# A change to a kernel

A Trainium2 kernel in Tile for eight cores. Each change is traced through the code before it is run; then its result is given, and at the end why.

## The inputs

From the reference program:

~~~python
kernel_name = 'mk_conv_attn_hybrid_d2_conv_nchw128_cc7736'
~~~

The reference program's inputs, by name, type and shape, before any split over the cores:

~~~text
x: bfloat16 [32, 128, 32, 32]
L0_conv_weight: bfloat16 [128, 128, 3, 3]
L0_conv_bias: bfloat16 [128]
L1_attn_ln_weight: bfloat16 [128]
L1_attn_ln_bias: bfloat16 [128]
L1_ffn_router_w: bfloat16 [128, 8]
L1_ffn_router_b: bfloat16 [8]
L1_ffn_expert_w: bfloat16 [8, 128, 128]
L1_ffn_expert_b: bfloat16 [8, 128]
~~~

## The kernel

This version passes the check below.

~~~python
import math
from contextlib import nullcontext
from concourse import bass, mybir
from concourse.libnrt import CoreAddress, get_dma_mask_from_physical
from concourse.masks import make_identity
from concourse.replica_groups import logical_to_physical_core_id
ACTF = mybir.ActivationFunctionType
ALU = mybir.AluOpType
AX = mybir.AxisListType
F32 = mybir.dt.float32
BF16 = mybir.dt.bfloat16
LN2 = math.log(2.0)
PSB = {"S": 2, "pa": 3, "m": 1}
def input_shard_spec():
    return {"x": (("core_a", "core_b", "hbm"), None, None, None)}
def kernel(tc, ins, outs):
    nc = tc.nc
    PE, ACT, DVE, POOL, SP = nc.tensor, nc.scalar, nc.vector, nc.gpsimd, nc.sync
    NI = 4
    out = outs[0]
    out_v = out[:, :, :, :].rearrange("(r i) c h w -> i c r (h w)", i=NI)
    def bc(ap, shape):
        return ap.broadcast_to(shape)
    with (
        tc.sbuf_pool(name="const", bufs=1) as cp,
        tc.sbuf_pool(name="big", bufs=2) as bp,
        tc.sbuf_pool(name="mid", bufs=2) as mp,
        tc.sbuf_pool(name="small", bufs=3) as sp,
        tc.tile_pool(name="dram", bufs=4, space=bass.MemoryType.DRAM) as dp,
        tc.psum_pool(name="ps", bufs=1) as pp,
    ):
        ACT.preload_act_table_set("natural_log_exp_and_others")
        pid = SP.partition_id()
        xr = cp.tile([128, NI, 1024], BF16, name="xr")
        def load_x(i):
            SP.dma_start(out=xr[:, i, :], in_=ins["x"][i].rearrange("c h w -> c (h w)"))
        load_x(0)
        wf = cp.tile([128, 128, 9], BF16, name="wf")
        ACT.dma_start(out=wf[:], in_=ins["L0_conv_weight"][:, :, :, :].rearrange("f c i j -> f c (i j)"))
        ident = cp.tile([128, 128], BF16, name="ident")
        make_identity(nc, ident[:])
        grp = cp.tile([128, 128], F32, name="grp")
        POOL.memset(grp[:], 0.25)
        g3 = grp[:].rearrange("p (a b) -> p a b", b=4)
        POOL.affine_select(out=g3, in_=g3, compare_op=ALU.is_ge, fill=0.0, base=0, pattern=[[-4, 32], [0, 4]], channel_multiplier=1)
        POOL.affine_select(out=g3, in_=g3, compare_op=ALU.is_ge, fill=0.0, base=3, pattern=[[4, 32], [0, 4]], channel_multiplier=-1)
        cbias = {}
        for v in (1e-5, 18 * LN2, 1e-6):
            t = cp.tile([128, 1], F32, name="c%d" % len(cbias))
            POOL.memset(t[:], float(v))
            cbias[v] = t
        xps = []
        for k in range(2):
            t = cp.tile([128, 3, 34, 32], BF16, name="xp%d" % k)
            DVE.memset(t[:, :, 0, :], 0.0)
            DVE.memset(t[:, :, 33, :], 0.0)
            DVE.memset(t[:, 0, :, 0:1], 0.0)
            DVE.memset(t[:, 2, :, 31:32], 0.0)
            xps.append(t)
        rows = {}
        for nm, key, n in (("cb", "L0_conv_bias", 128), ("lw", "L1_attn_ln_weight", 128), ("lb", "L1_attn_ln_bias", 128), ("rb", "L1_ffn_router_b", 8)):
            t = cp.tile([128, n], BF16, name=nm)
            ACT.dma_start(out=t[:], in_=ins[key][:].unsqueeze(0).broadcast_to([128, n]))
            rows[nm] = t
        for i in range(1, NI):
            load_x(i)
        we = cp.tile([128, 8, 128], BF16, name="we")
        ACT.dma_start(out=we[:], in_=ins["L1_ffn_expert_w"][:, :, :].rearrange("e d c -> d e c"))
        rw = cp.tile([128, 8], BF16, name="rw")
        ACT.dma_start(out=rw[:], in_=ins["L1_ffn_router_w"][:, :])
        evs = [cp.tile([128, 7, 512], BF16, name="ev%d" % k)[:] for k in range(7)]
        evs.append(xr[:].rearrange("p (a i) (b f) -> p (a i b) f", i=NI, f=512)[:, 0:7, :])
        st = [dict(parts=[]) for _ in range(NI)]
        def group_norm(imgs, on_act):
            n, nm = len(imgs), imgs[0]
            mv = sp.tile([128, n, 2], F32, name="mv%d" % nm, bufs=1)
            for k, i in enumerate(imgs):
                if on_act:
                    if k:
                        yield
                    junk = mp.tile([128, 1024], BF16, name="junk", tag="xn", bufs=1)
                    with tc.issue_after(st[1]["gr"].ins) if k else nullcontext():
                        ACT.activation(junk[:], xr[:, i, :], ACTF.Identity, scale=1.0 / 1024, accum_out=mv[:, k, 0:1])
                        ACT.activation(junk[:], xr[:, i, :], ACTF.Square, scale=1.0 / 32, accum_out=mv[:, k, 1:2])
                else:
                    gs = sp.tile([128, 2, 6], F32, name="gs%d" % nm, bufs=1)
                    for h in range(2):
                        DVE.bn_stats(out=gs[:, h, :], in_=xr[:, i, 512 * h : 512 * h + 512])
                    DVE.bn_aggr(out=mv[:, k, :], in_=gs[:].rearrange("p a b -> p (a b)"))
                    DVE.scalar_tensor_tensor(out=mv[:, k, 1:2], in0=mv[:, k, 0:1], scalar=mv[:, k, 0:1], in1=mv[:, k, 1:2], op0=ALU.mult, op1=ALU.add)
            yield
            pg = pp.tile([128, n, 2], F32, name="pg", tag="m", bufs=1)
            st[nm]["pg"] = PE.matmul(pg[:].rearrange("p a b -> p (a b)"), grp[:], mv[:].rearrange("p a b -> p (a b)"))
            gm = sp.tile([128, n, 2], F32, name="gm%d" % nm, bufs=1)
            DVE.tensor_copy(out=gm[:], in_=pg[:])
            gv = sp.tile([128, n], F32, name="gv%d" % nm, bufs=1)
            DVE.tensor_tensor(out=gv[:], in0=gm[:, :, 0], in1=gm[:, :, 0], op=ALU.mult)
            DVE.tensor_tensor(out=gv[:], in0=gm[:, :, 1], in1=gv[:], op=ALU.subtract)
            gl = sp.tile([128, n], F32, name="gl%d" % nm, bufs=1)
            ACT.activation(gl[:], gv[:], ACTF.Ln, bias=cbias[1e-5][:])
            gr = sp.tile([128, n], F32, name="gr%d" % nm, bufs=1)
            st[nm]["gr"] = ACT.activation(gr[:], gl[:], ACTF.Exp, scale=-0.5)
            gb = sp.tile([128, n], F32, name="gb%d" % nm, bufs=1)
            DVE.scalar_tensor_tensor(out=gb[:], in0=gm[:, :, 0], scalar=-1.0, in1=gr[:], op0=ALU.mult, op1=ALU.mult)
            for k, i in enumerate(imgs):
                st[i].update(gsc=gr[:, k : k + 1], gbi=gb[:, k : k + 1])
        def ln_stats(src, n, pre):
            bs = sp.tile([128, n, 6], F32, name=pre + "bs")
            mv = sp.tile([128, n, 2], F32, name=pre + "mv")
            for b in range(n):
                DVE.bn_stats(out=bs[:, b, :], in_=src[:, b, :])
                DVE.bn_aggr(out=mv[:, b, :], in_=bs[:, b, :])
            return mv
        def rstd_of(mv, n, eps, pre):
            lv = sp.tile([128, n], F32, name=pre + "lv")
            ACT.activation(lv[:], mv[:, :, 1], ACTF.Ln, bias=cbias[eps][:])
            r = sp.tile([128, n], F32, name=pre + "r")
            ACT.activation(r[:], lv[:], ACTF.Exp, scale=-0.5)
            return r
        def a_conv(i):
            d = st[i]
            xp = xps[i % 2]
            x3 = xr[:, i, :].rearrange("p (h w) -> p h w", w=32)
            for eng, j, o0, i0, n in ((DVE, 1, 0, 0, 32), (DVE if i == 2 else POOL, 0, 1, 0, 31), (DVE, 2, 0, 1, 31)):
                d["xl" + eng.engine.name] = eng.tensor_scalar(out=xp[:, j, 1:33, o0 : o0 + n], in0=x3[:, :, i0 : i0 + n], scalar1=d["gsc"], scalar2=d["gbi"], op0=ALU.mult, op1=ALU.add)
            t = mp.tile([128, 8, 128], F32, name="t", bufs=4)
            bs = sp.tile([128, 8, 6], F32, name="abs")
            mv = sp.tile([128, 8, 2], F32, name="amv")
            d.update(t=t, mv=mv)
            for h in range(0, 8, 2):
                pc = pp.tile([128, 2, 128], F32, name="pc", tag="pa", bufs=3)
                for k in range(2):
                    b = h + k
                    PE.matmul(pc[:, k, :], xr[:, i, 128 * b : 128 * b + 128], ident[:], start=True, stop=False)
                    for tap in (1, 4, 7, 2, 5, 8, 0, 3, 6):
                        ti, tj = divmod(tap, 3)
                        PE.matmul(pc[:, k, :], xp[:, tj, 4 * b + ti : 4 * b + ti + 4, :].rearrange("p a b -> p (a b)"), w["wt"][:, tap, :], start=False, stop=(tap == 6))
                    if k == 0:
                        yield
                DVE.tensor_tensor(out=t[:, h : h + 2, :], in0=pc[:], in1=bc(rows["cb"][:].unsqueeze(1), [128, 2, 128]), op=ALU.add)
                for b in range(h, h + 2):
                    DVE.bn_stats(out=bs[:, b, :], in_=t[:, b, :])
                    DVE.bn_aggr(out=mv[:, b, :], in_=bs[:, b, :])
                yield
        def a_chain(i):
            d = st[i]
            t, mv = d["t"], d["mv"]
            lv = sp.tile([128, 2, 8], F32, name="alv")
            DVE.tensor_scalar(out=lv[:, 0, :], in0=mv[:, :, 1], scalar1=1e-5, scalar2=None, op0=ALU.add)
            DVE.scalar_tensor_tensor(out=lv[:, 1, :], in0=lv[:, 0, :], scalar=1e-24 / 128, in1=mv[:, :, 1], op0=ALU.mult, op1=ALU.max)
            lq = sp.tile([128, 2, 8], F32, name="alq")
            ACT.activation(lq[:], lv[:], ACTF.Ln, scale=2.0**36)
            rs = sp.tile([128, 2, 8], F32, name="ars")
            ACT.activation(rs[:], lq[:], ACTF.Exp, scale=-0.5, bias=cbias[18 * LN2][:])
            rstd, xs = rs[:, 0, :], rs[:, 1, :]
            nmu = sp.tile([128, 8], F32, name="nmu")
            DVE.tensor_scalar(out=nmu[:], in0=mv[:, :, 0], scalar1=-1.0, scalar2=None, op0=ALU.mult)
            xb = sp.tile([128, 8], F32, name="xb")
            DVE.tensor_tensor(out=xb[:], in0=nmu[:], in1=xs, op=ALU.mult)
            xn = mp.tile([128, 8, 128], BF16, name="xn", bufs=1)
            z = mp.tile([128, 8, 128], BF16, name="z")
            zab = mp.tile([128, 8, 2, 128], BF16, name="zab")
            nd = 8 if i == 2 else 5
            for b in range(nd, 8):
                ACT.activation(xn[:, b, :], t[:, b, :], ACTF.Identity, scale=xs[:, b : b + 1], bias=xb[:, b : b + 1])
            for b in range(nd):
                DVE.tensor_scalar(out=xn[:, b, :], in0=t[:, b, :], scalar1=mv[:, b, 0:1], scalar2=xs[:, b : b + 1], op0=ALU.subtract, op1=ALU.mult)
            nM = sp.tile([128, 8], F32, name="nM")
            DVE.tensor_tensor(out=nM[:], in0=xs, in1=xs, op=ALU.mult)
            DVE.scalar_tensor_tensor(out=nM[:], in0=nM[:], scalar=-2.0, in1=mv[:, :, 1], op0=ALU.mult, op1=ALU.mult)
            eM = sp.tile([128, 2, 8], F32, name="eM")
            ACT.activation(eM[:, 0, :], nM[:], ACTF.Exp, scale=-1.0)
            ACT.activation(eM[:, 1, :], nM[:], ACTF.Exp, scale=1.0)
            rA = sp.tile([128, 8], F32, name="rA")
            d["rA"] = DVE.tensor_tensor(out=rA[:], in0=rstd, in1=eM[:, 0, :], op=ALU.mult)
            for b in range(8):
                POOL.tensor_scalar(out=z[:, b, :], in0=t[:, b, :], scalar1=nmu[:, b : b + 1], scalar2=rstd[:, b : b + 1], op0=ALU.add, op1=ALU.mult)
            for b in range(8):
                POOL.tensor_scalar(out=zab[:, b, 0, :], in0=t[:, b, :], scalar1=nmu[:, b : b + 1], scalar2=rA[:, b : b + 1], op0=ALU.add, op1=ALU.mult)
            POOL.tensor_tensor(out=t[:], in0=t[:], in1=bc(rows["lb"][:].unsqueeze(1), [128, 8, 128]), op=ALU.add)
            yield
            pt = pp.tile([128, 8, 128], BF16, name="pt", tag="S", bufs=2)
            for b in range(8):
                PE.transpose(pt[:, b, :], xn[:, b, :], ident[:])
            xnT = mp.tile([128, 1024], BF16, name="xnT")
            ACT.copy(xnT[:], pt[:].rearrange("p a b -> p (a b)"))
            d.update(xnT=xnT, nM=nM, eM=eM, z=z, zab=zab, tb=t)
        def stage_b(i):
            d = st[i]
            E = bp.tile([128, 8, 1024], BF16, name="E")
            rsum = sp.tile([128, 8], F32, name="rsum")
            ri = sp.tile([128, 8], F32, name="ri")
            xnT = d["xnT"]
            for m in range(8):
                ps = pp.tile([128, 1024], F32, name="ps", tag="S", bufs=2)
                for h in range(2):
                    PE.matmul(ps[:, 512 * h : 512 * h + 512], xnT[:, 128 * m : 128 * m + 128], xnT[:, 512 * h : 512 * h + 512])
                ACT.activation(E[:, m, :], ps[:], ACTF.Exp, scale=2.0 / 128, bias=d["nM"][:, m : m + 1], accum_out=rsum[:, m : m + 1])
                if m % 2 == 1:
                    DVE.reciprocal(out=ri[:, m - 1 : m + 1], in_=rsum[:, m - 1 : m + 1])
                    for b in (m - 1, m):
                        DVE.tensor_scalar(out=d["zab"][:, b, 1, :], in0=d["z"][:, b, :], scalar1=ri[:, b : b + 1], scalar2=-0.1, op0=ALU.mult, op1=ALU.mult)
                if m < 7:
                    yield
            sA = sp.tile([128, 8], F32, name="sA")
            DVE.scalar_tensor_tensor(out=sA[:], in0=ri[:], scalar=-0.1, in1=d["eM"][:, 1, :], op0=ALU.mult, op1=ALU.mult)
            d.update(E=E, sA=sA)
        def c_av(i, b0, n):
            d = st[i]
            E, z, zab, sA = d["E"], d["z"], d["zab"], d["sA"]
            u = mp.tile([128, n, 128], F32, name="u%d" % n, tag="u", bufs=2)
            y = mp.tile([128, n, 128], F32, name="y%d" % n, tag="y", bufs=2)
            bs = sp.tile([128, n, 6], F32, name="cbs%d" % n)
            mv = sp.tile([128, n, 2], F32, name="cmv%d" % n)
            for p in range(n // 2):
                pa = pp.tile([128, 2, 2, 128], F32, name="pa", tag="pa", bufs=3)
                for k in range(2):
                    q = 2 * p + k
                    nb = b0 + q
                    for m in range(8):
                        PE.matmul(pa[:, k].rearrange("p a b -> p (a b)"), E[:, m, 128 * nb : 128 * nb + 128], zab[:, m].rearrange("p a b -> p (a b)"), start=(m == 0), stop=False)
                    d["paN"] = PE.matmul(pa[:, k, 1, :], ident[:], z[:, nb, :], start=False, stop=True)
                    if k == 0:
                        yield
                for k in range(2):
                    q = 2 * p + k
                    ACT.activation(u[:, q, :], pa[:, k, 0, :], ACTF.Copy, scale=sA[:, b0 + q : b0 + q + 1])
                yl = DVE.tensor_tensor(out=y[:, 2 * p : 2 * p + 2, :], in0=pa[:, :, 1, :], in1=u[:, 2 * p : 2 * p + 2, :], op=ALU.add)
                for q in (2 * p, 2 * p + 1):
                    DVE.bn_stats(out=bs[:, q, :], in_=y[:, q, :])
                    DVE.bn_aggr(out=mv[:, q, :], in_=bs[:, q, :])
                if p < n // 2 - 1:
                    yield
            d["parts"].append(dict(b0=b0, n=n, y=y, mv=mv))
            d["yl"] = yl
        def c_chain(i, part, dma=True):
            d = st[i]
            pd = d["parts"][part]
            b0, n, y, mv = pd["b0"], pd["n"], pd["y"], pd["mv"]
            r2 = rstd_of(mv, n, 1e-6, "c%d" % n)
            nb2 = sp.tile([128, n], F32, name="nb2%d" % n)
            DVE.scalar_tensor_tensor(out=nb2[:], in0=mv[:, :, 0], scalar=-1.0, in1=r2[:], op0=ALU.mult, op1=ALU.mult)
            o = mp.tile([128, n, 128], BF16, name="o%d" % n, tag="o", bufs=2)
            t2b = mp.tile([128, n, 128], BF16, name="t2b%d" % n, tag="t2b", bufs=2)
            bs = sp.tile([128, n, 6], F32, name="ebs%d" % n)
            mv3 = sp.tile([128, n, 2], F32, name="emv%d" % n)
            nw = min(n, 4)
            stt = (i, part) in ((0, 0), (0, 1), (1, 0), (2, 0))
            if stt:
                yw = mp.tile([128, n, 128], F32, name="yw%d" % n, tag="u", bufs=2)
                for b in range(n):
                    DVE.scalar_tensor_tensor(out=yw[:, b, :], in0=y[:, b, :], scalar=mv[:, b, 0:1], in1=rows["lw"][:], op0=ALU.subtract, op1=ALU.mult)
                for b in range(n):
                    DVE.scalar_tensor_tensor(out=t2b[:, b, :], in0=yw[:, b, :], scalar=r2[:, b : b + 1], in1=d["tb"][:, b0 + b, :], op0=ALU.mult, op1=ALU.add)
                    DVE.bn_stats(out=bs[:, b, :], in_=t2b[:, b, :])
                    pd["cl"] = DVE.bn_aggr(out=mv3[:, b, :], in_=bs[:, b, :])
            for h in range(0 if stt else n // nw):
                sl = slice(nw * h, nw * h + nw)
                for b in range(nw * h, nw * h + nw):
                    ACT.activation(o[:, b, :], y[:, b, :], ACTF.Identity, scale=r2[:, b : b + 1], bias=nb2[:, b : b + 1])
                DVE.tensor_tensor(out=o[:, sl, :], in0=o[:, sl, :], in1=bc(rows["lw"][:].unsqueeze(1), [128, nw, 128]), op=ALU.mult)
                DVE.tensor_tensor(out=t2b[:, sl, :], in0=o[:, sl, :], in1=d["tb"][:, b0 + nw * h : b0 + nw * h + nw, :], op=ALU.add)
                for b in range(nw * h, nw * h + nw):
                    DVE.bn_stats(out=bs[:, b, :], in_=t2b[:, b, :])
                    pd["cl"] = DVE.bn_aggr(out=mv3[:, b, :], in_=bs[:, b, :])
            r3 = rstd_of(mv3, n, 1e-5, "e%d" % n)
            yield
            pt = pp.tile([128, n, 128], BF16, name="pt2", tag="m", bufs=1)
            for b in range(n):
                pd["pt"] = PE.transpose(pt[:, b, :], t2b[:, b, :], ident[:])
            t2T = mp.tile([128, n, 128], BF16, name="t2T%d" % n, tag="t2T", bufs=4)
            ACT.copy(t2T[:], pt[:])
            yield
            pl = pp.tile([128, n, 8], F32, name="pl", tag="m", bufs=1)
            for b in range(n):
                PE.matmul(pl[:, b, :], t2T[:, b, :], w["rwh"][:], start=True, stop=False)
                pd["pl"] = PE.matmul(pl[:, b, :], t2T[:, b, :], w["rwl"][:], start=False, stop=True)
            S8 = [128, n, 8]
            r3b = bc(r3[:].unsqueeze(2), S8)
            l = sp.tile(S8, F32, name="l%d" % n)
            DVE.tensor_tensor(out=l[:], in0=pl[:], in1=r3b, op=ALU.mult)
            DVE.tensor_tensor(out=l[:], in0=l[:], in1=bc(w["rbt"][:].unsqueeze(1), S8), op=ALU.add)
            mx = sp.tile(S8, F32, name="mx%d" % n)
            for b in range(n):
                DVE.max(out=mx[:, b, :], in_=l[:, b, :])
            dl = sp.tile([128, n, 9], F32, name="dl%d" % n)
            DVE.tensor_tensor(out=dl[:, :, 0:8], in0=l[:], in1=bc(mx[:, :, 0:1], S8), op=ALU.subtract)
            DVE.tensor_tensor(out=dl[:, :, 8:9], in0=mx[:, :, 1:2], in1=mx[:, :, 0:1], op=ALU.subtract)
            el = sp.tile([128, n, 9], F32, name="el%d" % n)
            ACT.activation(el[:], dl[:], ACTF.Exp)
            k1 = sp.tile(S8, F32, name="k1%d" % n)
            DVE.tensor_tensor(out=k1[:], in0=l[:], in1=bc(mx[:, :, 1:2], S8), op=ALU.is_ge)
            den = sp.tile([128, n, 1], F32, name="den%d" % n)
            DVE.tensor_scalar(out=den[:], in0=el[:, :, 8:9], scalar1=1.0, scalar2=None, op0=ALU.add)
            DVE.reciprocal(out=den[:], in_=den[:])
            DVE.tensor_tensor(out=k1[:], in0=k1[:], in1=el[:, :, 0:8], op=ALU.mult)
            g = sp.tile([128, 2, 8, 8], BF16, name="g%d" % n, bufs=2)
            if n < 8:
                POOL.memset(g[:], 0.0)
            DVE.tensor_tensor(out=k1[:], in0=k1[:], in1=bc(den[:], S8), op=ALU.mult)
            DVE.tensor_tensor(out=g[:, 0, :n, :], in0=k1[:], in1=r3b, op=ALU.mult)
            pd["gi"] = DVE.tensor_copy(out=g[:, 1, :n, :], in_=k1[:])
            pd.update(g=g, t2T=t2T, dma=dma)
            yield
            pgt = pp.tile([128, 128], BF16, name="pgt", tag="m", bufs=1)
            PE.transpose(pgt[:], g[:].rearrange("p a b e -> p (a b e)"), ident[:])
            gT = sp.tile([128, 128], BF16, name="gT")
            gl = DVE.tensor_copy(out=gT[:], in_=pgt[:])
            gbc = None
            if dma:
                gbc = bp.tile([128, 8, n, 128], BF16, name="gbc%d" % n, tag="gbc", bufs=4)
                gd = dp.tile([8, n, 128], BF16, name="gd%d" % n)
                SP.dma_start(out=gd[:, :, :].rearrange("e b t -> b e t"), in_=gT[0 : 8 * n, :])
                gl = SP.dma_start(out=gbc[:].rearrange("p a b t -> p (a b t)"), in_=gd[:, :, :].rearrange("e b t -> (e b t)").unsqueeze(0).broadcast_to([128, 8 * n * 128]))
            pd.update(gT=gT, gbc=gbc, gl=gl)
        def gather(i, ev, to, ob, k, last):
            if k == 0:
                gat["cm"] = tc.collective(replica_groups=[list(range(8))], shared_outs=list(ev), sems=last + 1, stream=i)
                gat["cc"] = gat["cm"].__enter__()
            cc = gat["cc"]
            for arm in tc.SwitchCoreId([mybir.EngineType.Pool], n=256):
                r = arm.logical % 8
                base = arm.logical - r
                phys = [logical_to_physical_core_id(base + c, arm.node_id_4) for c in range(8)]
                masks = [get_dma_mask_from_physical(phys[c], phys[0]) for c in range(8)]
                if r == 0:
                    if k == 0:
                        cc.wait_entry_barrier(synchronizes=list(ev))
                    cc.wait_inc(cc.sems[k], sum(bin(m).count("1") for m in masks[1:]), acquire=[to], expected_ns=4000)
                else:
                    dst = CoreAddress.from_physical(phys[0])
                    cc.remote_dma(to[:, r - 1, :], ob[:], remote_sem=cc.sems[k], pid=dst.pnc, routing_id=dst.rid, dma_engine_mask=masks[r])
            if k == last:
                gat["cm"].__exit__(None, None, None)
        def experts(pf, t2T, gT, zs, nb, b0, es):
            if 0 in es:
                PE.matmul(pf[:], ident[:], t2T, start=True, stop=False, skip_group_check=True)
                for k in range(nb):
                    PE.matmul(pf[:, 128 * k : 128 * k + 128], w["bsel"][:, b0 + k, :], gT[:], start=False, stop=False, skip_group_check=True)
            for e in es:
                PE.matmul(pf[:], w["wec"][:, e, :], zs[:, e, :], start=False, stop=(e == 7), skip_group_check=True)
        def send(i, part, b0, ob, N):
            ev = evs[2 * i : 2 * i + 2]
            to = ev[part][:, :, 128 * b0 : 128 * b0 + N]
            gather(i, ev, to, ob, part + (b0 > 0), 2 if i == 3 else 1)
            return to
        def put(i, c0, N, ob, ev):
            after = st[i + 1]["parts"][1 - i]["gl"] if i < 2 and (i, c0) != (0, 0) else st[1]["parts"][0]["gl"] if i == 0 else None
            with tc.issue_after(after.ins) if after else nullcontext(), tc.If(pid == 0):
                SP.dma_start(out=out_v[i][:, 0, c0 : c0 + N], in_=ob[:])
                SP.dma_start(out=out_v[i][:, 1:8, c0 : c0 + N], in_=ev)
        def stage_d(i, part, after, npool):
            pd = st[i]["parts"][part]
            N = 512
            if pd["gbc"] is None:
                g = pd["g"]
                pd["gbc"] = bp.tile([128, 8, 4, 128], BF16, name="gbcp", tag="gbc", bufs=4)
                for e in range(0, 8, 2):
                    pb = pp.tile([128, 2, 4, 128], F32, name="pbd", tag="S", bufs=2)
                    for c in range(2):
                        for b in range(4):
                            PE.matmul(pb[:, c, b, :], bc(g[:, 0, b, e + c : e + c + 1], [128, 128]), ident[:])
                    for c in range(2):
                        ACT.copy(pd["gbc"][:, e + c], pb[:, c])
                yield
            gb = pd["gbc"][:].rearrange("p e b t -> p e (b t)")
            t2T = pd["t2T"][:].rearrange("p a b -> p (a b)")
            e0 = npool if i == 2 and part == 1 else 0
            with tc.issue_after(after().ins):
                for e in range(e0, e0 + 8 - npool, 2):
                    k = min(2, e0 + 8 - npool - e)
                    DVE.tensor_tensor(out=gb[:, e : e + k, :], in0=bc(t2T.unsqueeze(1), [128, k, N]), in1=gb[:, e : e + k, :], op=ALU.mult)
            for e in range(0, npool) if e0 else range(8 - npool, 8):
                POOL.tensor_tensor(out=gb[:, e, :], in0=t2T, in1=gb[:, e, :], op=ALU.mult)
            yield
            with tc.issue_after(st[3]["paN"].ins if part == 0 else st[3]["parts"][0]["pl"].ins) if i == 2 else nullcontext():
                pf = pp.tile([128, N], F32, name="pf", tag="pa", bufs=3)
                experts(pf, t2T, pd["gT"], gb, 4, 0, range(8))
            ob = mp.tile([128, N], BF16, name="ob", tag="ob", bufs=3)
            ACT.copy(ob[:], pf[:])
            ev = send(i, part, 0, ob, N)
            yield
            put(i, 128 * pd["b0"], N, ob, ev)
        def stage_e(i, part, b0, nb):
            pd = st[i]["parts"][part]
            N = 128 * nb
            g = pd["g"]
            t2T = pd["t2T"][:, b0 : b0 + nb, :].rearrange("p a b -> p (a b)")
            zs = bp.tile([128, 8, N], BF16, name="zs%d" % N, tag="gbc", bufs=4)
            q = 512 // N
            t2q = bc(t2T.unsqueeze(1), [128, q, N])
            def gates(e):
                pb = pp.tile([128, 2, q, N], F32, name="pb%d" % N, tag="S", bufs=2)
                for k in range(2 * q):
                    for b in range(nb):
                        PE.matmul(pb[:, k // q, k % q, 128 * b : 128 * b + 128], bc(g[:, 0, b0 + b, e + k : e + k + 1], [128, 128]), ident[:])
                c = 0 if e % (4 * q) == 0 else 1
                if c:
                    DVE.tensor_tensor(out=zs[:, e : e + q, :], in0=pb[:, 0], in1=t2q, op=ALU.mult)
                z1 = zs[:, e + c * q : e + 2 * q, :]
                for h in range(c, 2):
                    ACT.copy(zs[:, e + h * q : e + h * q + q, :], pb[:, h])
                DVE.tensor_tensor(out=z1, in0=bc(t2T.unsqueeze(1), [128, (2 - c) * q, N]), in1=z1, op=ALU.mult)
            with tc.issue_after(st[3]["parts"][1]["pt"].ins):
                gates(0)
                gates(2 * q)
            yield
            pf = pp.tile([128, N], F32, name="pf%d" % N, tag="pa", bufs=3)
            experts(pf, t2T, pd["gT"], zs, nb, b0, range(2 * q))
            if q == 1:
                gates(4)
                experts(pf, t2T, pd["gT"], zs, nb, b0, (2, 3))
                gates(6)
                experts(pf, t2T, pd["gT"], zs, nb, b0, (4, 5))
                experts(pf, t2T, pd["gT"], zs, nb, b0, (6, 7))
            else:
                experts(pf, t2T, pd["gT"], zs, nb, b0, (4, 5, 6, 7))
            ob = mp.tile([128, N], BF16, name="ob%d" % N, tag="ob", bufs=3)
            ACT.copy(ob[:], pf[:])
            ev = send(i, part, b0, ob, N)
            yield
            put(i, 128 * (pd["b0"] + b0), N, ob, ev)
        def conv_weights():
            wt = cp.tile([128, 9, 128], BF16, name="wt")
            for t0 in range(0, 9, 8):
                n = min(8, 9 - t0)
                pw = pp.tile([128, 8, 128], BF16, name="pw", tag="S", bufs=2)
                for k in range(n):
                    PE.transpose(pw[:, k, :], wf[:, :, t0 + k], ident[:])
                ACT.copy(wt[:, t0 : t0 + n, :], pw[:, :n, :])
            w["wt"] = wt
        def other_weights():
            o128 = cp.tile([128, 128], BF16, name="o128")
            POOL.memset(o128[:], 1.0 / 128)
            wec = cp.tile([128, 8, 128], BF16, name="wec")
            for h in range(2):
                pm = pp.tile([128, 4, 128], F32, name="pm", tag="m", bufs=1)
                PE.matmul(pm[:].rearrange("p a b -> p (a b)"), o128[:], we[:, 4 * h : 4 * h + 4, :].rearrange("p a b -> p (a b)"))
                DVE.tensor_tensor(out=wec[:, 4 * h : 4 * h + 4, :], in0=we[:, 4 * h : 4 * h + 4, :], in1=pm[:], op=ALU.subtract)
                yield
            pm = pp.tile([128, 8], F32, name="pm", tag="m", bufs=1)
            PE.matmul(pm[:], o128[:], rw[:])
            rwc = cp.tile([128, 8], F32, name="rwc")
            rwh = cp.tile([128, 8], BF16, name="rwh")
            rwl = cp.tile([128, 8], BF16, name="rwl")
            DVE.tensor_tensor(out=rwc[:], in0=rw[:], in1=pm[:], op=ALU.subtract)
            DVE.tensor_copy(out=rwh[:], in_=rwc[:])
            DVE.tensor_tensor(out=rwl[:], in0=rwc[:], in1=rwh[:], op=ALU.subtract)
            tie = cp.tile([128, 8], F32, name="tie")
            POOL.iota(tie[:], [[1, 8]], base=0, channel_multiplier=0, allow_small_or_imprecise_dtypes=True)
            rbt = cp.tile([128, 8], F32, name="rbt")
            with tc.issue_after(st[1]["xlDVE"].ins):
                DVE.scalar_tensor_tensor(out=rbt[:], in0=tie[:], scalar=-1e-7, in1=rows["rb"][:], op0=ALU.mult, op1=ALU.add)
            bsel = cp.tile([128, 8, 128], BF16, name="bsel")
            POOL.memset(bsel[:], 0.0)
            for b in range(8):
                SP.dma_start(out=bsel[64 + 8 * b : 72 + 8 * b, b, :], in_=ins["L1_ffn_expert_b"][:, :])
            w.update(rwh=rwh, rwl=rwl, rbt=rbt, wec=wec, bsel=bsel)
        def steps(gen, n=100):
            for _ in range(n):
                try:
                    next(gen)
                except StopIteration:
                    return
        def mix(*gens):
            gens = list(gens)
            while gens:
                for g in list(gens):
                    try:
                        next(g)
                    except StopIteration:
                        gens.remove(g)
        w, gat = {}, {}
        G = dict(gn0=group_norm([0], False), gn1=group_norm([1], True), gn2=group_norm([2, 3], True), ow=other_weights())
        for i in range(NI):
            G["cv%d" % i], G["ac%d" % i], G["sb%d" % i] = a_conv(i), a_chain(i), stage_b(i)
            for k, c in enumerate("ab"):
                G["av%d%s" % (i, c)] = c_av(i, 4 * k, 4)
                G["cc%d%s" % (i, c)] = c_chain(i, k, dma=(i < 2 or (i, k) == (2, 0)))
        for i in range(2):
            for k, c in enumerate("ab"):
                G["d%d%s" % (i, c)] = stage_d(i, k, lambda i=i: st[i + 1]["yl"], 3)
        for k, c in enumerate("ab"):
            G["d2" + c] = stage_d(2, k, lambda k=k: st[2]["parts"][1]["cl"] if k == 0 else st[3]["parts"][0]["cl"], 4 if k == 0 else 2)
        G["d3a"], G["d3b"], G["d3c"] = stage_e(3, 0, 0, 4), stage_e(3, 1, 0, 2), stage_e(3, 1, 2, 2)
        def go(plan):
            for tok in plan.split():
                name, _, n = tok.partition("*")
                for _ in range(int(n or 1)):
                    next(G[name], None)
        warm = cp.tile([128, 512], BF16, name="warm")
        DVE.memset(warm[:], 0.0)
        pwm = pp.tile([128, 512], F32, name="pwm", tag="S", bufs=2)
        for _ in range(8):
            PE.matmul(pwm[:], warm[:, :128], warm[:])
        go("gn0*2")
        with tc.issue_after(st[0]["gr"].ins):
            conv_weights()
            go("gn1 gn2")
        with tc.issue_after(st[0]["pg"].ins):
            for _ in range(6):
                PE.matmul(pwm[:], warm[:, :128], warm[:])
        go("cv0*4 gn1 gn2 cv0*5 ac0")
        go("cv1*3 ac0*2 cv1*2 gn2 cv1*4 ac1")
        go("sb0*2 cv2 sb0 cv2 sb0 cv2 sb0 ac1*2 ow cv2 sb0 cv2 sb0 ow cv2 sb0 cv2 ow sb0 cv2*2 ow*2")
        go("av0a*3 sb1*2 av0a*2 ac2 sb1 cc0a av0b sb1 av0b sb1 cc0a av0b sb1 av0b*2 sb1 cc0b cc0a sb1")
        go("ac2*2 cc0a cc0b av1a*2 sb2 cc0b av1a sb2 cv3 av1a*2 cc1a cv3 cc0b*2 cv3")
        go("av1b sb2 cv3 av1b sb2 cv3 av1b sb2 av1b*2 cc1b sb2 cv3*2 d0a cc1a sb2 cv3 sb2 cc1a cv3*3 sb2*2 ac3 d0b cc1b")
        go("d0a cc1a*2 d0b cc1b av2a*2 ac3*2 sb3 av2a sb3 cc1b*2 d0a*2 d0b*2 av2a*2 cc2a sb3 av2b sb3 cc2a av2b sb3 cc2a av2b sb3 cc2a av2b*2 cc2b sb3*3")
        go("d1a d1b av3a*2 d1a cc2b av3a cc2b av3a cc2b*2 av3b d2a av3b*3 cc3a*3 cc3b cc3a d1b d2b d1a d1b cc3b d2a")
        go("cc3b d2b d3a d2b cc3b d3a d2a d2b d3b*2 d3a d3c*2 d3b d3c")
~~~

## The check

Each version is built for the chip and then run in the instruction-level simulator with its race detector on. The run must end, and the outputs must be finite and agree with the reference within bounds. A version can fail by a data race, a semaphore race, a deadlock, NaN or inf, wrong values, a read of memory that it has not written, or a refusal by the build. The simulator fills memory that was never written with NaN and refuses most reads of bytes that still belong to an earlier tile. Tile gives a tile its slot at its first write; tiles of one tag take their slots in the order in which the code first writes them, while other ready work may be reordered; a deadlock over slots is found when the kernel is built. The race detector takes semaphore waits and drains, with what follows from them, as order. Queue order serves between TensorE's matmuls and transposes, except in the row-tile case below; on another engine it does not order a compute instruction's write after an earlier compute instruction's read, whatever the distance. It also counts as data races, when nothing orders them, two engines on one PSUM bank and 32-partition quadrant, reads included; two matmuls from different row tiles of one tiling mode into one bank and quadrant; and two Pool instructions in which different Q7 cores both read or both write the same 16 partitions, the cores being counted from each operand's start partition. A wait on an engine's compute instruction covers its earlier compute instructions. Most reads of SBUF or PSUM bytes last written under another tensor's name are refused, padding included.

## Change 1, to the kernel above

~~~diff
--- before.py
+++ after.py
@@ -360,6 +360,10 @@
                     for c in range(2):
                         for b in range(4):
                             PE.matmul(pb[:, c, b, :], bc(g[:, 0, b, e + c : e + c + 1], [128, 128]), ident[:])
+                    if e == 4:
+                        for c in range(2):
+                            POOL.tensor_tensor(out=pd["gbc"][:, e + c], in0=pd["t2T"][:], in1=pb[:, c], op=ALU.mult)
+                        continue
                     for c in range(2):
                         ACT.copy(pd["gbc"][:, e + c], pb[:, c])
                 yield
~~~

### Trace

1. The diff has one hunk, in `stage_d`, inside `if pd["gbc"] is None:`. For `e == 4` it adds two `POOL.tensor_tensor` instructions, with `out=pd["gbc"][:, e + c]`, `in0=pd["t2T"][:]`, `in1=pb[:, c]`, and a `continue` that skips the two `ACT.copy` calls for that `e`. Buffers touched: `gbcp` (SBUF, tag "gbc"), `t2T4` (SBUF), and `pbd` (PSUM, tag "S", 2 slots). No semaphore is named and no shape is new.

2. Is the branch reached? `pd["gbc"]` is None when `c_chain` ran with `dma` false: `dma=(i < 2 or (i, k) == (2, 0))`. For i=2, k=1 this gives False, and `d2b` is `stage_d(2, 1, ..., 2)`. Parts of image 3 also have `dma` false, but they go to `stage_e`. So the block runs once, from the first `d2b` token in the next-to-last `go` line. By then `cc2b` has been advanced in the `av2b*2 cc2b`, `cc2b`, `cc2b`, `cc2b*2` tokens, five steps, so `g`, `t2T` and `gT` are set and `pd["gbc"]` holds None. The block executes.

3. Loop by hand: `range(0, 8, 2)` gives e = 0, 2, 4, 6.
   e=0: `pb` is [128, 2, 4, 128] F32, 4096 bytes per partition, two banks; eight matmuls fill it; ACT copies c=0 and c=1 into gbc[:,0] and gbc[:,1].
   e=2: the same into entries 2 and 3.
   e=4: a fresh `pb`; the eight matmuls use gates e=4 and 5; then Pool is asked for two instructions, reading `pb[:, 0]` (first bank) and `pb[:, 1]` (second bank), writing entries 4 and 5.
   e=6: ACT copies into entries 6 and 7.

4. Are the operands of the new instruction legal for Pool? `out` is a [128, 4, 128] BF16 SBUF slice, and `in0` is a [128, 4, 128] BF16 SBUF tile; both fit. `in1=pb[:, c]` comes from `pp.tile([128, 2, 4, 128], F32, name="pbd", tag="S", bufs=2)`, and `pp` is `tc.psum_pool`. It is a PSUM operand. The Trainium skill's page "PSUM — Partial Sum Buffer" says GpSimd can neither read nor write PSUM, and that any GpSimd op with a PSUM operand fails the compiler back end's verifier. The engine is pinned by `POOL = nc.gpsimd`, so no automatic engine choice can move the instruction to another engine. In the kernel's other Pool calls, the operands are SBUF tiles: `t`, `z`, `zab`, `gb`, `t2T`, `g`, `bsel`. The new access is refused.

5. Does the refusal depend on a schedule? The instruction is emitted unconditionally at e=4 in a Python loop that is fully unrolled, on every core. It is therefore certain whenever the kernel is built, before any simulation.

6. Were the refusal absent, would the values hold? After the `yield`, `e0 = npool if i == 2 and part == 1 else 0` gives e0 = 2. The DVE loop runs e from 2 to below 8 with step 2: pairs 2–3, 4–5, 6–7, each `gb[:, e : e + k, :]` multiplied by t2T in place. Pool handles `range(0, npool)`, entries 0 and 1. Entries 4 and 5 would already hold t2T times gate from the added instructions, then be multiplied by t2T again by DVE. They would hold t2T squared times gate for experts 4 and 5, feeding `experts(...)` and the output of image 2, second half. So a second fault, wrong values, lies behind the first.

7. Slots and ordering: the `pb` slot at e=4 would be released by Pool's reads instead of ACT's, and the tag's two slots still have a finite set of readers. The readers' inputs are ready: `t2T` is written by `ACT.copy(t2T[:], pt[:])` in `c_chain`'s second step, long before, under its own name. No cycle arises from this. The DVE multiply of entries 4–5 would be ordered after Pool's write by the tile dependency. No space is added, since no tile is new.

8. Weighing: two faults are present. The PSUM read by Pool is met at the build on every schedule; the double multiply by t2T would appear only in a run that the build never allows. The forecast is a refusal by the build for an operand that Pool cannot reach.

Verdict before the run: the build refuses it (chance of passing: 2 in 100).

### Result

The version was refused by the build.

~~~text
ValueError: I-3393 (InstTensorTensor): ins[1], tensor 'pbd_3384', is in PSUM, which the Pool engine (nc.gpsimd) cannot read or write, and the compiler refuses it. Issue this instruction on nc.vector or nc.scalar, or give it a tensor in SBUF
~~~

## Trying a fix

Step 4 found this fault: the message's ins[1], `pbd_3384`, is the PSUM tile `pb` passed as `in1=pb[:, c]` to Pool. DVE can read it and keeps the fused product. Step 6's second multiply of entries 4 and 5 must go too.

~~~diff
--- before.py
+++ after.py
@@ -363,5 +363,5 @@
                     if e == 4:
                         for c in range(2):
-                            POOL.tensor_tensor(out=pd["gbc"][:, e + c], in0=pd["t2T"][:], in1=pb[:, c], op=ALU.mult)
+                            DVE.tensor_tensor(out=pd["gbc"][:, e + c], in0=pd["t2T"][:], in1=pb[:, c], op=ALU.mult)
                         continue
                     for c in range(2):
@@ -373,4 +373,6 @@
             with tc.issue_after(after().ins):
                 for e in range(e0, e0 + 8 - npool, 2):
+                    if e0 and e == 4:
+                        continue
                     k = min(2, e0 + 8 - npool - e)
                     DVE.tensor_tensor(out=gb[:, e : e + k, :], in0=bc(t2T.unsqueeze(1), [128, k, N]), in1=gb[:, e : e + k, :], op=ALU.mult)
~~~

DVE may take one PSUM input, and `stage_e` already multiplies `pb` by `t2T` there. With `e0` = 2, only `d2b` skips the pair 4 and 5; every entry is then multiplied once: 0 and 1 on Pool, the rest on DVE. No tile or byte is added. The remaining risk is a changed order on DVE around the two slots of tag "S", but both inputs come from earlier work, so a cycle is unlikely. Chance of passing: 92 in 100.

The patched version passed the check.

The patched version passed the check and was not run on a chip. The refusal is cured: the pair for experts 4 and 5 is still multiplied straight out of PSUM, now on DVE, and the skip leaves each entry with one multiplication. Given up is Pool as the engine of that product. The two hunks ran together, so neither is proven alone. No other printed Pool call takes a PSUM tile.

## Why change 1 failed

The rule comes from the message and from the Trainium skill's page "PSUM — Partial Sum Buffer": Pool can neither read nor write PSUM. Before the change, `ACT.copy(pd["gbc"][:, e + c], pb[:, c])` evacuated every `pb` of `stage_d` on an engine that reads PSUM, and Pool saw only the SBUF copies.

The second fault follows from plain arithmetic: a factor folded in at the evacuation must be dropped from the later in-place loop.

On a chip. The build refuses this version, so no program exists and nothing reaches a chip.

The trace in hindsight. The forecast was right and by the true cause. Steps 4 and 5 decided it, and both hold on that point.

Step 4's list of the other Pool operands is incomplete: `xp`, `xr`, `grp` and `o128`, for example, are missing, and they are SBUF tiles too. Recounted: 2 × 4 × 128 × 4 = 4096 bytes, two banks; five `cc2b` calls, in four tokens, precede the first `d2b`, but `c_chain` has three `yield` lines, so the fourth call ends it and the fifth, which step 2 counts as an advance, does nothing; the DVE pairs with `e0` 2 and `npool` 2 are 2–3, 4–5 and 6–7.

Step 6's second fault, `t2T` applied twice to entries 4 and 5, was not run; the patched version avoids it by skipping `e == 4` in the DVE loop. The refusal settles the operand's legality only. Step 7 speaks of Pool's reads releasing the slot, which no run tested; the pass shows the slots and the order to be sound with DVE as the reader.

To carry over. When a change moves the evacuation of a matmul result to another engine, look up which pool each operand's tile comes from: a Pool instruction with a PSUM operand is refused. When it also folds in arithmetic, check whether a later loop applies the same factor again.
